# A change to a kernel

A Trainium2 kernel in raw Bass. Each change is traced through the code before it is run; then its result is given, and at the end why.

## The inputs

From the reference program:

~~~python
kernel_name = 'mk_cond_resid_d2_seqx_r2_b4e9fa'
~~~

The reference program's inputs, by name, type and shape:

~~~text
x: float32 [8, 512, 512]
cond_256: float32 [8, 128]
mask_SxS_bk1: bool [512, 512]
L0_cond_Wq: float32 [512, 512]
L0_cond_Wk: float32 [512, 512]
L0_cond_Wv: float32 [512, 512]
L0_cond_Wo: float32 [512, 512]
L0_cond_rms_scale: float32 [512]
L0_cond_Wc: float32 [1024, 128]
L0_cond_bc: float32 [1024]
L1_cond_q_right: float32 [4, 128]
L1_cond_spectral_gate: float32 [1, 1, 1, 128]
~~~

## The kernel

This version passes the check below. Parts that the changes do not touch are left out, as marked.

~~~python
from contextlib import ExitStack
import concourse.bass as bass
from concourse import mybir
ALU = mybir.AluOpType
ACT = mybir.ActivationFunctionType
AX_X = mybir.AxisListType.X
F32 = mybir.dt.float32
F32R = mybir.dt.float32r
BF16 = mybir.dt.bfloat16
U8 = mybir.dt.uint8
P = 128
B, S, E = 8, 512, 512
H, D = 16, 32
C = 128
KC = E // P
TC = S // P
HG = P // D
NG = H // HG
U = B * NG
TILES = TC * HG
N = U * TILES
RING, SLOTS = 12, HG + 1
EARLY = ((4, range(0, 3)), (5, range(3, 6)), (6, range(6, 9)))
EARLY_END = 9
SCORE_AHEAD, MASK_AHEAD, EXP_AHEAD = 7, 5, 2
SCORE_BANKS, TURN_BANKS = 3, 3
ALL, HALVES = tuple(range(TC)), ((0, 1), (2, 3))
GROUPS = [(u, ALL) for u in range(U - 2)] + [(u, half) for half in HALVES for u in (U - 2, U - 1)]
V = len(GROUPS)
ORDER = [(v, u, i, c) for v, (u, chunks) in enumerate(GROUPS) for i in range(HG) for c in chunks]
SIZE = [HG * len(chunks) for _, chunks in GROUPS]
FIRST = [sum(SIZE[:v]) for v in range(V + 1)]
KIND = ["early"] * NG + ["whole"] * (U - 2 - NG) + ["half"] * 4
GROUP_OF = {(u, c): v for v, (u, chunks) in enumerate(GROUPS) for c in chunks}
VALUES_AT = {"early": 1, "whole": 1, "half": 1}
INVERT_AT = {'early': 2, 'whole': 0, 'half': 0}
SPREAD_AT = {"half": 1}
SCALE_OUT_AT = {'early': 2, 'whole': 1, 'half': 2}
NORM_AT = {'early': 6, 'whole': 3, 'half': 4}
HI_AT = {"half": 6}
LO_AT = {'half': 6}
MASKS = {'early': (1, 1, 1, 1, 0, 4, 0, 0, 2, 2, 0, 0, 2, 0, 2, 0), 'whole': (2, 1, 1, 0, 0, 3, 1, 1, 1, 0, 2, 1, 1, 1, 1, 0), 'half': (0, 1, 2, 2, 1, 1, 1, 0)}
EXPS = {'early': (0, 4, 2, 1, 1, 2, 0, 0, 0, 1, 1, 1, 0, 1, 1, 1), 'whole': (0, 5, 2, 0, 0, 0, 2, 0, 2, 1, 0, 0, 3, 1, 0, 0), 'half': (0, 2, 1, 1, 1, 2, 0, 1)}
BY_ACT = {'early': '0111011110011001', 'whole': '0101010101010101', 'half': '01010011'}
BY_ACT = "".join(BY_ACT[kind] for kind in KIND)
CHUNKS, LATE = TC * B - 3, (TC * B - 3, TC * B - 2, TC * B - 1)
POOL_GROUPS, LATE_X = V - 5, TC * (B - 1)
PROJECT_AT = {m: [(m + NG, at) for at in (3, 4, 4, 6, 6, 8, 9, 10, 10, 12, 13, 14)] for m in range(CHUNKS - 3)}
PROJECT_AT[CHUNKS - 3] = [(V - 4, at) for at in (3, 3, 4, 4, 4, 4, 5, 5, 5, 6, 6, 7)]
# ... lines 50 to 52 left out
LATE_SHIFTS = {V - 4: (V - 4 - NG,), V - 3: (V - 3 - NG, LATE_X), V - 2: (LATE_X + 1, LATE_X + 2), V - 1: (LATE_X + 3,)}
SQUARE = {(m + NG + 1, 0): m for m in range(CHUNKS - 1)} | {(V - 1, 2): CHUNKS - 1}
RESCALE = {(m + NG + 1, 1): m for m in range(CHUNKS - 1)} | {(V - 1, 2): CHUNKS - 1}
RESIDUAL = {(m + NG + 1, 1 if m < CHUNKS - 3 else 3): m for m in range(CHUNKS - 1)} | {(V - 1, 6): CHUNKS - 1}
WARM = 10
MASKED = 1e30
QSCALE = -float(D) ** -0.5
RMS_EPS, NORM_EPS = 1e-6, 1e-8
def f32(ap):
    return ap.bitcast(F32)
class Rows:
    def __init__(self, nc, ctx, scr):
        self.q = ctx.enter_context(nc.sbuf_tensor("q_rows", [P, 2, HG, S], F32R))
        self.k = ctx.enter_context(nc.sbuf_tensor("k_rows", [P, 2, HG, S], F32R))
        self.q_in = [ctx.enter_context(nc.semaphore(f"q_in{i}")) for i in range(2)]
        self.k_in = [ctx.enter_context(nc.semaphore(f"k_in{i}")) for i in range(2)]
        self.last_k_in = ctx.enter_context(nc.semaphore("last_k_in"))
        self.scr = scr
    def load_q(self, sp, u, r):
        sp.dma_start(f32(self.q[r * D:(r + 1) * D, u % 2]),
                     self.scr["q"][u, r % 2].rearrange("(i d) t -> d i t", d=D)).then_inc(self.q_in[u % 2], 16)
    def load_k(self, sp, u, r):
        sp.dma_start(f32(self.k_of(u)[r * D:(r + 1) * D]),
                     self.scr["k"][u, r // 2].rearrange("(i d) t -> d i t", d=D)).then_inc(
                         self.last_k_in if u == U - 1 else self.k_in[u % 2], 16)
    def k_of(self, u):
        return self.last_k if u == U - 1 else self.k[:, u % 2]
class Scores:
    def __init__(self, nc, ctx, rows, mask_bias, probs, score_ps):
        self.rows, self.mask_bias, self.probs, self.ps = rows, mask_bias, probs, score_ps
        self.den = ctx.enter_context(nc.sbuf_tensor("den", [P, 2, HG, TC], F32))
        self.least = ctx.enter_context(nc.sbuf_tensor("least", [P, 32], F32))
        self.scored, self.masked, self.exped, self.turned, self.inverted, self.spread, self.passed = [
            ctx.enter_context(nc.semaphore(n))
            for n in ("scored", "masked", "exped", "turned", "inverted", "spread", "passed")]
    def score(self, pe, n):
        v, u, i, c = ORDER[n]
        if n == FIRST[v]:
            pe.wait_ge(self.rows.q_in[u % 2], 64 * (u // 2 + 1))
            if u == U - 1:
                pe.wait_ge(self.rows.last_k_in, 64)
            else:
                pe.wait_ge(self.rows.k_in[u % 2], 64 * (u // 2 + 1))
        if n >= SCORE_BANKS:
            pe.wait_ge(self.masked, n - SCORE_BANKS + 1)
        pe.matmul(self.ps[:, n % SCORE_BANKS, :], self.rows.q[:, u % 2, i, c * P:(c + 1) * P], self.rows.k_of(u)[:, i, :],
                  start=True, stop=True).then_inc(self.scored, 1)
    def mask(self, dve, n):
        v, u, i, c = ORDER[n]
        dve.wait_ge(self.scored, n + 1)
        if n >= RING:
            dve.wait_ge(self.turned, n - RING + 1)
        dve.sem_inc(self.passed, 1)
        dve.tensor_tensor_reduce(self.probs[:, n % RING, :], self.ps[:, n % SCORE_BANKS, :], self.mask_bias[:, c, :], 1.0,
                                 3e38, ALU.add, ALU.min, self.least[:, n % 32:n % 32 + 1]).then_inc(self.masked, 1)
    def exp(self, act, n):
        v, u, i, c = ORDER[n]
        act.wait_ge(self.masked, n + 1)
        if n == FIRST[v] and v >= 2:
            act.wait_ge(self.inverted, v - 1)
        act.activation(self.probs[:, n % RING, :], self.probs[:, n % RING, :], ACT.Exp,
                       bias=self.least[:, n % 32:n % 32 + 1], scale=-1.0,
                       accum_out=self.den[:, v % 2, i, c:c + 1]).then_inc(self.exped, 1)
def projections(nc, held, block, banks, xT, wT, scr, raw, setup, rows, scores, late, done, wo_hi, wo_lo, mask, condT,
                cond, wcT, bc, rms_scale, q_right, gate, mod_scr, mask_bias, rot, ident):
    with ExitStack() as ctx:
        def sb(name, shape, dt):
            return ctx.enter_context(nc.sbuf_tensor(name, shape, dt))
        def sem(name):
            return held.enter_context(nc.semaphore(name))
        x_raw = [raw[:, 0], raw[:, 1]]
        w_raw = [raw[:, 2], raw[:, 3]]
        w_hi = [sb(f"w_hi_{n}", [P, KC, E], F32R) for n in "qkv"] + [wo_hi]
        w_lo = [sb(f"w_lo_{n}", [P, KC, E], F32R) for n in "qkv"] + [wo_lo]
        x_hi = sb("x_hi", [P, 2, KC, S], F32R)
        x_lo = sb("x_lo", [P, 2, KC, S], F32R)
        qk_hi = [late[:, j, :].bitcast(F32R) for j in range(4)]
        qk_lo = [late[:, 4 + j, :].bitcast(F32R) for j in range(4)]
        v_out = sb("v_out", [P, 4, E], F32)
# ... lines 132 to 150 left out
        mod = sb("mod", [B, 2 * E], F32)
        neg_half = sb("neg_half", [P, 1], F32)
        left = w_raw[0].rearrange("p k (i d) -> p k i d", i=4)
        right = w_raw[1].rearrange("p k (j d) -> p k j d", j=4)
# ... lines 155 to 169 left out
        x_hi_ready, x_lo_ready = sem("x_hi_ready"), sem("x_lo_ready")
        v_copied = sem("v_copied")
        qk_hi_ready = sem("qk_hi_ready")
        projected, qk_lo_ready, v_stored, qk_stored, mod_stored = done
        VT, QKT = TC, 2 * NG
        TASKS = VT + QKT
        W_ORDER = (2, 0, 1, 3)
        LOADED = 16 * 8
        @block.sync
        def _(sp):
            def load_x(b, p):
                sp.dma_start(x_raw[p], xT[b].rearrange("(k p) t -> p k t", p=P)).then_inc(x_in[p], 16)
            def load_w(n):
                sp.dma_start(w_raw[n % 2], wT[W_ORDER[n]].rearrange("(k p) e -> p k e", p=P)).then_inc(w_in[n % 2], 16)
# ... lines 184 to 194 left out
            sp.dma_start(quat[:, 8:12, :], q_right.partition_broadcast(P)).then_inc(loaded, 16)
            sp.dma_start(gate_b[:, :], gate.partition_broadcast(P)).then_inc(loaded, 16)
            sp.dma_start(wc[:, :], wcT).then_inc(loaded, 16)
            sp.dma_start(bc8[:, :], bc.partition_broadcast(B)).then_inc(loaded, 16)
            sp.dma_start(rms8[:, :], rms_scale.partition_broadcast(B)).then_inc(loaded, 16)
            load_x(1, 1)
            sp.wait_ge(second_lo, KC)
            load_w(3)
            def store_v(b, c):
                sp.wait_ge(v_copied, VT * b + c + 1)
                sp.dma_start(scr["v"][b, c], v_out[:, c, :]).then_inc(v_stored[c], 16)
            def store_qk(b, which, g):
                sp.wait_ge(qk_lo_ready, QKT * b + NG * which + g + 1)
                to = scr["qk"[which]][b * NG + g]
                sp.dma_start(to[0], late[:, g, :]).then_inc(qk_stored[g], 16)
                sp.dma_start(to[1], late[:, 4 + g, :]).then_inc(qk_stored[g], 16)
            def batch(b, p, more, unit=None):
                for c in range(TC):
                    store_v(b, c)
                    if unit == 1:
                        rows.load_q(sp, 1, c)
                        rows.load_k(sp, 1, c)
                if more:
                    if not (isinstance(b, int) and b == 0):
                        sp.wait_ge(x_lo_ready, b)
                    load_x(b + 2, p)
                for which in range(2):
                    if unit == 0 and which == 1:
                        sp.wait_ge(mod_ready, 1)
                        sp.dma_start(mod_scr, mod[:, :]).then_inc(mod_stored, 16)
                        sp.wait_ge(rot_ready, 1)
                        sp.wait_ge(x_lo_ready, B - 1)
                        for g in range(2):
                            sp.wait_ge(qk_stored[g], 64)
                    for g in range(NG):
                        store_qk(b, which, g)
                        if unit == 0 and which == 1:
                            rows.load_q(sp, 0, g)
                            rows.load_k(sp, 0, g)
# ... lines 234 to 241 left out
        def _(act):
            def split_w(n):
                act.wait_ge(w_in[n % 2], 16)
                act.activation(w_hi[W_ORDER[n]][:, :, :], w_raw[n % 2], ACT.Copy).then_inc(w_hi_ready, 1)
            def split_x(b, p):
                act.wait_ge(x_in[p], 8 * (b + p))
                if not (isinstance(b, int) and b < 2):
                    act.wait_ge(projected, TASKS * (b - 1))
                act.activation(x_hi[:, p], x_raw[p], ACT.Copy).then_inc(x_hi_ready, 1)
            def batch(b, p, more, first=False, last=False):
                for c in range(VT):
                    act.wait_ge(projected, TASKS * b + c + 1)
                    if not first:
                        act.wait_ge(v_stored[c], 16 * b)
                    act.activation(v_out[:, c, :], proj[:, c, :], ACT.Copy).then_inc(v_copied, 1)
                if first:
                    split_w(2)
                for m in range(QKT):
                    act.wait_ge(projected, TASKS * b + VT + m + 1)
                    if not (first and m < 4):
                        act.wait_ge(qk_stored[m % 4], 64 * b + 32 * (m // 4))
                    act.activation(qk_hi[m % 4], proj[:, m % 4, :], ACT.Copy,
                                   scale=QSCALE if m < NG else 1.0).then_inc(qk_hi_ready, 1)
                    if first and m == NG - 1:
                        act.wait_ge(loaded, LOADED)
                        act.activation(c_sig[:, :], cT[:, :], ACT.Exp, scale=-1.0).then_inc(sig_exp, 1)
                    if m == (NG if first else 1) and more:
                        split_x(b + 1, 1 - p)
                    for after, tiles in EARLY:
                        for n in tiles if last and m == after + 1 else ():
                            scores.exp(act, n)
            act.dma_start(x_raw[0][:, 0], xT[0, 0:P, :]).then_inc(first_x_in[0], 16)
            for k in range(KC):
                act.wait_ge(first_w_in[k], 16)
                act.activation(w_hi[2][:, k], w_raw[0][:, k], ACT.Copy).then_inc(first_hi, 1)
                act.wait_ge(first_x_in[k], 16)
                act.activation(x_hi[:, 0, k], x_raw[0][:, k], ACT.Copy).then_inc(first_hi, 1)
# ... lines 279 to 288 left out
            def split_w(n):
                dve.wait_ge(w_hi_ready, n - 1)
                dve.tensor_tensor(w_lo[W_ORDER[n]][:, :, :], w_raw[n % 2], f32(w_hi[W_ORDER[n]][:, :, :]),
                                  ALU.subtract).then_inc(w_lo_ready, 1)
            def split_x(b, p):
                dve.wait_ge(x_hi_ready, b)
                dve.tensor_tensor(x_lo[:, p], x_raw[p], f32(x_hi[:, p]), ALU.subtract).then_inc(x_lo_ready, 1)
            done = [0]
            def link(ins):
                done[0] += 1
                ins.then_inc(dve_step, 1)
                dve.wait_ge(dve_step, done[0])
# ... lines 301 to 313 left out
            def batch(b, p, more, first=False, last=False):
                for m in range(QKT):
                    dve.wait_ge(qk_hi_ready, QKT * b + m + 1)
                    dve.scalar_tensor_tensor(qk_lo[m % 4], proj[:, m % 4, :], QSCALE if m < NG else 1.0,
                                             late[:, m % 4, :], ALU.mult, ALU.subtract).then_inc(qk_lo_ready, 1)
                    if first and m == NG - 1:
                        mask_and_gate()
                    if m == (NG if first else 1) and more:
                        split_x(b + 1, 1 - p)
                    if last and m == 0:
                        dve.wait_ge(rot_ready, 1)
                    for after, tiles in EARLY:
                        for n in tiles if last and m == after else ():
                            scores.mask(dve, n)
# ... lines 328 to 351 left out
        def _(pe):
            def warm():
                pe.wait_ge(warm_set, 1)
                for _ in range(WARM):
                    last = pe.matmul(banks[:, 7, :], mask_bias[:, 0, 0:P], mask_bias[:, 0, :], start=True, stop=True)
                last.then_inc(warmed, 1)
            def first_values():
                for k in range(KC):
                    for way, hi_count, lo_count in ((0, 2, 0), (1, 2, 1), (2, 2, 2)) if k < KC - 1 else ():
                        pe.wait_ge(first_hi, 2 * k + hi_count)
                        if lo_count:
                            pe.wait_ge(first_lo, 2 * k + lo_count)
                        for c in range(VT):
                            x_part, w_part = x_lo if way == 2 else x_hi, w_lo if way == 1 else w_hi
                            pe.matmul(proj[:, c, :], x_part[:, 0, k, c * P:(c + 1) * P], w_part[2][:, k, :],
                                      start=(k == 0 and way == 0), stop=False)
                pe.wait_ge(first_lo, 2 * KC)
                for c in range(VT):
                    t = slice(c * P, (c + 1) * P)
                    pe.matmul(proj[:, c, :], x_hi[:, 0, KC - 1, t], w_hi[2][:, KC - 1, :], start=False, stop=False)
                    pe.matmul(proj[:, c, :], x_hi[:, 0, KC - 1, t], w_lo[2][:, KC - 1, :], start=False, stop=False)
                    pe.matmul(proj[:, c, :], x_lo[:, 0, KC - 1, t], w_hi[2][:, KC - 1, :], start=False,
                              stop=True).then_inc(projected, 1)
            def passes(out, hi, lo, other_hi, other_lo, second=False):
                for k in range(KC):
                    if second:
                        pe.wait_ge(second_lo, k + 1)
                    pe.matmul(out, hi(k), other_hi(k), start=(k == 0), stop=False)
                    pe.matmul(out, hi(k), other_lo(k), start=False, stop=False)
                    last = pe.matmul(out, lo(k), other_hi(k), start=False, stop=(k == KC - 1))
                last.then_inc(projected, 1)
            def batch(b, p, first=False, last=False):
                if first:
                    first_values()
                for c in range(VT) if not first else ():
                    if c == 0:
                        pe.wait_ge(x_lo_ready, b)
                    pe.wait_ge(qk_lo_ready, QKT * b - 4 + c + 1)
                    t = slice(c * P, (c + 1) * P)
                    passes(proj[:, c, :], lambda k: x_hi[:, p, k, t], lambda k: x_lo[:, p, k, t],
                           lambda k: w_hi[2][:, k, :], lambda k: w_lo[2][:, k, :])
                for m in range(QKT):
                    if m < 4:
                        pe.wait_ge(v_copied, VT * b + m + 1)
                    else:
                        pe.wait_ge(qk_lo_ready, QKT * b + m - 3)
                    w = m // NG
                    if first and m == NG:
                        pe.wait_ge(w_lo_ready, 1)
                    e = slice((m % NG) * P, (m % NG + 1) * P)
                    passes(proj[:, m % 4, :], lambda k: w_hi[w][:, k, e], lambda k: w_lo[w][:, k, e],
                           lambda k: x_hi[:, p, k, :], lambda k: x_lo[:, p, k, :], second=first and m == 0)
                    for after, tiles in EARLY:
                        for n in tiles if last and m == after else ():
                            if n == 0:
                                pe.wait_ge(mod_ready, 1)
                            scores.score(pe, n)
# ... lines 409 to 421 left out
        def _(pool):
            done = [0]
            def link(ins):
                done[0] += 1
                ins.then_inc(pool_step, 1)
                pool.wait_ge(pool_step, done[0])
# ... lines 428 to 472 left out
            for i in range(4):
                last = pool.tensor_scalar(rot[:, i, i, :], rot[:, i, i, :], 1.0, 1.0, ALU.mult, ALU.add)
            last.then_inc(rot_ready, 1)
def attention(nc, held, block, banks, x, scr, rows, scores, late, late_x, done, mod_scr, out, rot, ident, wo_hi, wo_lo):
    with ExitStack() as ctx:
        def sb(name, shape, dt=F32):
            return ctx.enter_context(nc.sbuf_tensor(name, shape, dt))
        def sem(name):
            return held.enter_context(nc.semaphore(name))
        probs, den = scores.probs, scores.den
        scored, masked, exped, turned = scores.scored, scores.masked, scores.exped, scores.turned
        inverted, spread, passed = scores.inverted, scores.spread, scores.passed
        projected, qk_lo_ready, v_stored, qk_stored, mod_stored = done
        values_and_k = sb("v_sb", [P, 2, TC, E], F32R)
        v_sb = f32(values_and_k[:, :, :, :])
        turned_probs = sb("turned_probs", [P, SLOTS, TC, S])
        inv = sb("inv", [P, HG, TC])
        inv_d = sb("inv_d", [P, TC, HG, D])
        inv_T = sb("inv_T", [P, S])
        o_T = sb("o_T", [P, S])
        o_hi = sb("o_hi", [P, 2, NG, S], F32R)
        o_lo = sb("o_lo", [P, 2, NG, S], F32R)
        mod = sb("mod_b", [P, 2, 2 * E])
        x_s = late[:, 4:6, :]
        scaled = sb("scaled", [P, E])
        junk = sb("junk", [P, E], BF16)
# ... lines 499 to 505 left out
        acc = late[:, 6:8, :]
        turn_ps, value_ps, y_ps = [banks[:, j, :] for j in (0, 1, 4)], banks[:, 2, :], banks[:, 3, :]
        late_ps = banks[:, 5:8, :]
        v_in = [sem(f"v_in{i}") for i in range(2)]
        mod_in = [sem(f"mod_in{i}") for i in range(2)]
        x_in = [sem(f"xc_in{i}") for i in range(2)]
        stored = [sem(f"stored{i}") for i in range(2)]
# ... lines 513 to 526 left out
        PLACES = []
# ... lines 528 to 532 left out
        PLACE = {what: at for at, what in enumerate(PLACES)}
        def by_act(n):
            return BY_ACT[n] == "1"
        def outs(eng, n):
            return BY_ACT[:n + 1].count("1" if eng == "act" else "0")
        def turn_bank(what, n):
            return turn_ps[PLACE[what, n] % TURN_BANKS]
        def bank_free(pe, what, n):
            at = PLACE[what, n] - TURN_BANKS
            kind, n = PLACES[at] if at >= 0 else (None, 0)
            if kind == "scale":
                pe.wait_ge(scale_out, n + 1)
            elif kind == "tile" and by_act(n):
                pe.wait_ge(out_act, outs("act", n))
            elif kind == "tile":
                pe.wait_ge(out_dve, outs("dve", n))
        def span(chunks):
            return slice(chunks[0] * P, (chunks[-1] + 1) * P)
        def take_waits(eng):
            eng.sem_inc(passed, 1)
        def rotation_products(eng, to, chunk):
            return eng.tensor_tensor(to.rearrange("p j (i d) -> p j i d", i=4), rot[:, :, :, :],
                                     chunk.rearrange("p (j d) -> p j d", j=4).unsqueeze(2).to_broadcast([P, 4, 4, C]),
                                     ALU.mult)
        rows.last_k = values_and_k[:, 0]
# ... lines 558 to 564 left out
        def x_of(m):
            return late_x[:, m % TC] if m >= LATE_X else x_s[:, m % 2]
        def y_of(m):
            return y_ps if m < CHUNKS else late_ps[:, m - CHUNKS, :]
        @block.sync
        def _(sp):
            def load_unit(u):
                if u >= 2:
                    sp.wait_ge(scored, TILES * (u - 1))
                for r in range(4):
                    rows.load_q(sp, u, r)
                    if u < U - 1:
                        rows.load_k(sp, u, r)
            def load_v(b):
                if b >= 2:
                    sp.wait_ge(valued, NG * (b - 1))
                sp.dma_start(v_sb[:, b % 2], scr["v"][b].rearrange("c p e -> p c e")).then_inc(v_in[b % 2], 16)
            def load_mod(b):
                if b >= 2:
                    sp.wait_ge(summed, TC * (b - 1))
                sp.dma_start(mod[:, b % 2], mod_scr[b].partition_broadcast(P)).then_inc(mod_in[b % 2], 16)
            def load_x(b, c):
                if TC * b + c >= 2:
                    sp.wait_ge(rotated, TC * b + c - 1)
                sp.dma_start(x_s[:, c % 2], x[b, c * P:(c + 1) * P, :]).then_inc(x_in[c % 2], 16)
            def store(m):
                b, c = m // TC, m % TC
                sp.wait_ge(rotated, m + 1)
                sp.dma_start(out[b, c * P:(c + 1) * P, :], acc[:, c % 2]).then_inc(stored[c % 2], 16)
            for j in range(4):
                sp.wait_ge(v_stored[j], 16 * B)
            load_v(0)
            for j in range(4):
                sp.wait_ge(qk_stored[j], 16 * 4 * B)
            sp.wait_ge(mod_stored, 16)
            for v, (u, chunks) in enumerate(GROUPS):
                b, g = u // NG, u % NG
                if NG <= v < NG + LATE_X:
                    load_x(v // NG - 1, v % NG)
                if v >= NG + 2:
                    store(v - NG - 2)
# ... lines 606 to 608 left out
                    sp.wait_ge(valued, NG * (B - 1))
                    for r in range(4):
                        rows.load_k(sp, U - 1, r)
                if g == 0:
                    load_mod(b)
                if g == 1 and b + 1 < B:
                    load_v(b + 1)
                if v == V - 5:
                    for c in range(TC):
                        sp.dma_start(late_x[:, c], x[B - 1, c * P:(c + 1) * P, :]).then_inc(late_in[c], 16)
            store(CHUNKS - 1)
            for j, m in enumerate(LATE):
# ... lines 621 to 627 left out
        def _(pe):
# ... lines 629 to 637 left out
            def turn_scale(v):
                pe.wait_ge(spread, v + 1)
                bank_free(pe, "scale", v)
                for c in GROUPS[v][1]:
                    last = pe.transpose(turn_bank("scale", v)[:, c * P:(c + 1) * P],
                                        inv_d[:, c].rearrange("p i d -> p (i d)"), ident[:, :])
                last.then_inc(scale_turned, 1)
            def values(v, part):
# ... lines 646 to 649 left out
                if part == 0:
                    if v == 0:
                        pe.wait_ge(qk_lo_ready, 2 * NG * B)
                    pe.wait_ge(out_act, outs("act", FIRST[v + 1] - 1))
                    pe.wait_ge(out_dve, outs("dve", FIRST[v + 1] - 1))
                    if v > 0:
                        pe.wait_ge(normed if v <= POOL_GROUPS else o_ready, v)
                for i in range(HG):
                    h = HG * g + i
                    last = pe.matmul(value_ps[i * D:(i + 1) * D, cols], v_sb[:, b % 2, part, h * D:(h + 1) * D],
                                     turned_probs[:, (HG * u + i) % SLOTS, part, cols],
                                     start=(part == 0), stop=(part == TC - 1))
                if part == TC - 1:
                    last.then_inc(valued, 1)
            def project(m, part):
                b, c = m // TC, m % TC
                k, way = part // 3, part % 3
                if way == 0:
                    pe.wait_ge(o_ready, GROUP_OF[NG * b + k, c] + 1)
                if part == 0 and 0 < m < CHUNKS:
                    pe.wait_ge(scaled_ready, m)
                if part == 0 and m >= CHUNKS:
                    pe.wait_ge(masked, N)
                t = slice(c * P, (c + 1) * P)
                left = o_lo if way == 2 else o_hi
                right = wo_lo if way == 1 else wo_hi
                last = pe.matmul(y_of(m), left[:, b % 2, k, t], right[:, k, :], start=(part == 0), stop=(part == 11))
                if part == 11:
                    last.then_inc(y_ready, 1)
            for n, (v, u, i, c) in enumerate(ORDER):
                t = n - FIRST[v]
# ... lines 681 to 683 left out
                    turn_scale(v - 1)
                if EARLY_END <= n + SCORE_AHEAD < N:
                    scores.score(pe, n + SCORE_AHEAD)
                for m, places in PROJECT_AT.items():
                    for part, (group, at) in enumerate(places):
                        if FIRST[group] + at == n:
                            project(m, part)
# ... lines 691 to 705 left out
        def _(dve):
            def invert(v):
                dve.wait_ge(exped, FIRST[v + 1])
                chunks = slice(GROUPS[v][1][0], GROUPS[v][1][-1] + 1)
                if v > 0:
                    dve.wait_ge(spread, v)
                dve.reciprocal(inv[:, :, chunks], den[:, v % 2, :, chunks]).then_inc(inverted, 1)
            def move_out(n):
                v, u, i, c = ORDER[n]
                h = HG * u + i
                dve.wait_ge(turned, n + 1)
                if h >= SLOTS:
                    dve.wait_ge(valued, GROUP_OF[(h - SLOTS) // HG, c] + 1)
                dve.tensor_copy(turned_probs[:, h % SLOTS, :, c * P:(c + 1) * P],
                                turn_bank("tile", n).rearrange("p (j t) -> p j t", j=TC)).then_inc(out_dve, 1)
            def norm(v):
                cols = span(GROUPS[v][1])
                dve.wait_ge(valued, v + 1)
                dve.wait_ge(scale_out, v + 1)
                if v > 0:
                    dve.wait_ge(o_ready, v)
                to = o_T if v < POOL_GROUPS else value_ps
                dve.tensor_tensor(to[:, cols], value_ps[:, cols], inv_T[:, cols], ALU.mult).then_inc(normed, 1)
            def split_lo(v):
                u, chunks = GROUPS[v]
                b, g, cols = u // NG, u % NG, span(chunks)
                dve.wait_ge(o_hi_ready, v + 1)
                dve.tensor_tensor(o_lo[:, b % 2, g, cols], value_ps[:, cols], f32(o_hi[:, b % 2, g, cols]),
                                  ALU.subtract).then_inc(o_ready, 1)
            def rescale(m):
                b = m // TC
                if m % TC == 0:
                    dve.wait_ge(mod_in[b % 2], 16 * (b // 2 + 1))
                dve.wait_ge(squared, m + 1)
                if m > 0:
                    dve.wait_ge(summed, m)
                dve.tensor_tensor(scaled[:, :], y_of(m), mod[:, b % 2, E:], ALU.mult).then_inc(scaled_ready, 1)
            def residual(m):
                c = m % TC
                dve.wait_ge(scaled_ready, m + 1)
                dve.wait_ge(rstd_ready, m + 1)
                dve.wait_ge(shifted, m + 1)
                dve.scalar_tensor_tensor(x_of(m), scaled[:, :], rstd[:, c % 2:c % 2 + 1], x_of(m),
                                         ALU.mult, ALU.add).then_inc(summed, 1)
            def late_rescale(j):
                y = y_of(LATE[j])
                dve.wait_ge(late_squared, j + 1)
                dve.tensor_tensor(y, y, mod[:, 1, E:], ALU.mult).then_inc(late_scaled, 1)
            def late_residual(j):
                y = y_of(LATE[j])
                dve.wait_ge(late_scaled, j + 1)
                dve.wait_ge(late_rstd_ready, j + 1)
                dve.wait_ge(shifted, LATE[j] + 1)
                dve.scalar_tensor_tensor(y, y, late_rstd[:, j:j + 1], x_of(LATE[j]), ALU.mult, ALU.add).then_inc(
                    late_summed, 1)
            def late_products(j):
                dve.wait_ge(turned, N)
                dve.wait_ge(late_summed, j + 1)
                rotation_products(dve, late_mix[j], y_of(LATE[j])).then_inc(late_mixed, 1)
            for c in range(TC):
                dve.wait_ge(v_stored[c], 16 * B)
            masks = MASK_AHEAD
            for n, (v, u, i, c) in enumerate(ORDER):
                t = n - FIRST[v]
# ... lines 770 to 772 left out
                    if EARLY_END <= masks < N:
                        scores.mask(dve, masks)
                    masks += 1
                if (v, t) in RESCALE:
                    rescale(RESCALE[v, t])
                if (v, t) in RESIDUAL:
                    residual(RESIDUAL[v, t])
# ... lines 780 to 803 left out
        def _(act):
# ... lines 805 to 813 left out
            def spread_inverse(v):
                chunks = slice(GROUPS[v][1][0], GROUPS[v][1][-1] + 1)
                act.wait_ge(inverted, v + 1)
                act.wait_ge(scale_turned, v)
                act.activation(inv_d[:, chunks], inv[:, :, chunks].rearrange("p i c -> p c i").unsqueeze(3)
                               .to_broadcast([P, len(GROUPS[v][1]), HG, D]), ACT.Copy).then_inc(spread, 1)
            def move_scale(v):
                cols = span(GROUPS[v][1])
                act.wait_ge(scale_turned, v + 1)
                if v > 0:
                    act.wait_ge(normed, v)
                act.activation(inv_T[:, cols], turn_bank("scale", v)[:, cols], ACT.Copy).then_inc(scale_out, 1)
            def split_hi(v):
                u, chunks = GROUPS[v]
                b, g, cols = u // NG, u % NG, span(chunks)
                act.wait_ge(normed, v + 1)
                act.activation(o_hi[:, b % 2, g, cols], value_ps[:, cols], ACT.Copy).then_inc(o_hi_ready, 1)
# ... lines 831 to 839 left out
            def late_square(j):
                act.wait_ge(y_ready, LATE[j] + 1)
                act.wait_ge(squared, CHUNKS)
                if j > 0:
                    act.wait_ge(late_squared, j)
                act.activation(junk[:, :], y_of(LATE[j]), ACT.Square,
                               accum_out=late_sum_sq[:, j:j + 1]).then_inc(late_squared, 1)
            for c in range(TC):
                act.wait_ge(v_stored[c], 16 * B)
            exps = EXP_AHEAD
            for n, (v, u, i, c) in enumerate(ORDER):
                t = n - FIRST[v]
# ... lines 852 to 878 left out
            def spread_inverse(u):
                pool.wait_ge(inverted, u + 1)
                if u > 0:
                    pool.wait_ge(scale_turned, u)
                pool.tensor_copy(inv_d[:, :, :, :], inv[:, :, :].rearrange("p i c -> p c i").unsqueeze(3)
                                 .to_broadcast([P, TC, HG, D])).then_inc(spread, 1)
# ... lines 885 to 914 left out
            def late_rms(j):
                to = late_rstd[:, j:j + 1]
                pool.wait_ge(late_squared, j + 1)
                pool.tensor_scalar(to, late_sum_sq[:, j:j + 1], 1.0 / E, RMS_EPS, ALU.mult, ALU.add).then_inc(late_mean, 1)
                pool.wait_ge(late_mean, j + 1)
                pool.tensor_tensor(to, to, neg_half[:, :], ALU.pow).then_inc(late_rstd_ready, 1)
# ... lines 921 to 955 left out
def program(nc, x, xT, cond, condT, mask, wT, rms_scale, wcT, bc, q_right, gate, out):
    scr = {n: nc.dram_tensor(f"{n}_scratch", (B * NG, 2, P, S), F32, kind="Internal").ap() for n in "qk"}
    scr["v"] = nc.dram_tensor("v_scratch", (B, TC, P, E), F32, kind="Internal").ap()
    mod_scr = nc.dram_tensor("mod_scratch", (B, 2 * E), F32, kind="Internal").ap()
    with ExitStack() as ctx:
        wo_hi = ctx.enter_context(nc.sbuf_tensor("wo_hi", [P, KC, E], F32R))
        wo_lo = ctx.enter_context(nc.sbuf_tensor("wo_lo", [P, KC, E], F32R))
        mask_bias = ctx.enter_context(nc.sbuf_tensor("mask_bias", [P, TC, S], BF16))
        rot = ctx.enter_context(nc.sbuf_tensor("rot", [P, 4, 4, C], F32))
        ident = ctx.enter_context(nc.sbuf_tensor("ident", [P, P], F32))
        with nc.sbuf_tensor("raw", [P, 4, KC, S], F32) as raw:
            pass
        with nc.sbuf_tensor("over_q_and_k", [P, 3, KC, S], F32), nc.sbuf_tensor("late_x", [P, TC, E], F32) as late_x:
            pass
        rows = Rows(nc, ctx, scr)
        late = ctx.enter_context(nc.sbuf_tensor("late", [P, 8, 512], F32))
        with nc.sbuf_tensor("setup", [P, RING * S], F32) as setup:
            pass
        probs = ctx.enter_context(nc.sbuf_tensor("probs", [P, RING, S], F32))
        banks = ctx.enter_context(nc.psum_tensor("banks", [P, 8, 512], F32))
        scores = Scores(nc, ctx, rows, mask_bias, probs, banks[:, 8 - SCORE_BANKS:8, :])
        projected, qk_lo_ready, mod_stored = [ctx.enter_context(nc.semaphore(n))
                                              for n in ("projected", "qk_lo_ready", "mod_stored")]
        v_stored = [ctx.enter_context(nc.semaphore(f"v_stored{i}")) for i in range(4)]
        qk_stored = [ctx.enter_context(nc.semaphore(f"qk_stored{i}")) for i in range(4)]
        done = projected, qk_lo_ready, v_stored, qk_stored, mod_stored
        block = ctx.enter_context(nc.Block())
        projections(nc, ctx, block, banks, xT, wT, scr, raw, setup, rows, scores, late, done, wo_hi, wo_lo, mask,
                    condT, cond, wcT, bc, rms_scale, q_right, gate, mod_scr, mask_bias, rot, ident)
        attention(nc, ctx, block, banks, x, scr, rows, scores, late, late_x, done, mod_scr, out, rot, ident, wo_hi, wo_lo)
def kernel(**inputs):
    import numpy as np
    import concourse.bacc as bacc
    from concourse.bass_utils import run_bass_kernel_spmd
    def laid(a):
        return np.ascontiguousarray(a)
    nc = bacc.Bacc("TRN2", target_bir_lowering=False, num_devices=1)
    x, cond = np.asarray(inputs["x"]), np.asarray(inputs["cond_256"])
    arrays = {
        "x": laid(x),
        "xT": laid(x.transpose(0, 2, 1)),
        "cond": laid(cond.reshape(-1)),
        "condT": laid(cond.T),
        "mask": laid(np.asarray(inputs["mask_SxS_bk1"]).view(np.int32)),
        "wqT": laid(np.asarray(inputs["L0_cond_Wq"]).T),
        "wkT": laid(np.asarray(inputs["L0_cond_Wk"]).T),
        "wvT": laid(np.asarray(inputs["L0_cond_Wv"]).T),
        "woT": laid(np.asarray(inputs["L0_cond_Wo"]).T),
        "rms_scale": laid(inputs["L0_cond_rms_scale"]),
        "wcT": laid(np.asarray(inputs["L0_cond_Wc"]).T),
        "bc": laid(inputs["L0_cond_bc"]),
        "q_right": laid(np.asarray(inputs["L1_cond_q_right"]).reshape(-1)),
        "gate": laid(np.asarray(inputs["L1_cond_spectral_gate"]).reshape(-1)),
    }
    dram = {n: nc.dram_tensor(f"in_{n}", a.shape, mybir.dt.from_np(a.dtype), kind="ExternalInput").ap()
            for n, a in arrays.items()}
    out = nc.dram_tensor("out_0", (B, S, E), F32, kind="ExternalOutput").ap()
    program(nc, dram["x"], dram["xT"], dram["cond"], dram["condT"], dram["mask"],
            [dram["wqT"], dram["wkT"], dram["wvT"], dram["woT"]], dram["rms_scale"], dram["wcT"], dram["bc"],
            dram["q_right"], dram["gate"], out)
    r = run_bass_kernel_spmd(nc, [{f"in_{n}": a for n, a in arrays.items()}], core_ids=[0])
    return r.results[0]["out_0"]
~~~

## The check

Each version is built for the chip and then run in the instruction-level simulator with its race detector on. The run must end, and the outputs must be finite and agree with the reference within bounds. A version can fail by a data race, a semaphore race, a deadlock, NaN or inf, wrong values, a read of memory that it has not written, or a refusal by the build. The simulator fills memory that was never written with NaN and refuses most reads of bytes that still belong to an earlier tile. The race detector takes semaphore waits and drains, with what follows from them, as order. Queue order serves between TensorE's matmuls and transposes, except in the row-tile case below; on another engine it does not order a compute instruction's write after an earlier compute instruction's read, whatever the distance. It also counts as data races, when nothing orders them, two engines on one PSUM bank and 32-partition quadrant, reads included; two matmuls from different row tiles of one tiling mode into one bank and quadrant; and two Pool instructions in which different Q7 cores both read or both write the same 16 partitions, the cores being counted from each operand's start partition. A wait on an engine's compute instruction covers its earlier compute instructions. Most reads of SBUF or PSUM bytes last written under another tensor's name are refused, padding included.

## Change 1, to the kernel above

~~~diff
--- before.py
+++ after.py
@@ -33,16 +33,18 @@
 KIND = ["early"] * NG + ["whole"] * (U - 2 - NG) + ["half"] * 4
 GROUP_OF = {(u, c): v for v, (u, chunks) in enumerate(GROUPS) for c in chunks}
 VALUES_AT = {"early": 1, "whole": 1, "half": 1}
-INVERT_AT = {'early': 2, 'whole': 0, 'half': 0}
+INVERT_AT = {'early': 0, 'whole': 0, 'half': 0}
 SPREAD_AT = {"half": 1}
-SCALE_OUT_AT = {'early': 2, 'whole': 1, 'half': 2}
-NORM_AT = {'early': 6, 'whole': 3, 'half': 4}
+SCALE_OUT_AT = {'early': 1, 'whole': 1, 'half': 2}
+NORM_AT = {'early': 3, 'whole': 3, 'half': 4}
 HI_AT = {"half": 6}
 LO_AT = {'half': 6}
-MASKS = {'early': (1, 1, 1, 1, 0, 4, 0, 0, 2, 2, 0, 0, 2, 0, 2, 0), 'whole': (2, 1, 1, 0, 0, 3, 1, 1, 1, 0, 2, 1, 1, 1, 1, 0), 'half': (0, 1, 2, 2, 1, 1, 1, 0)}
-EXPS = {'early': (0, 4, 2, 1, 1, 2, 0, 0, 0, 1, 1, 1, 0, 1, 1, 1), 'whole': (0, 5, 2, 0, 0, 0, 2, 0, 2, 1, 0, 0, 3, 1, 0, 0), 'half': (0, 2, 1, 1, 1, 2, 0, 1)}
-BY_ACT = {'early': '0111011110011001', 'whole': '0101010101010101', 'half': '01010011'}
+MASKS = {'early': (2, 1, 1, 0, 0, 3, 1, 1, 1, 0, 2, 1, 1, 1, 1, 0), 'whole': (2, 1, 1, 0, 0, 3, 1, 1, 1, 0, 2, 1, 1, 1, 1, 0), 'half': (0, 1, 2, 2, 1, 1, 1, 0)}
+EXPS = {'early': (0, 5, 2, 0, 0, 0, 2, 0, 2, 1, 0, 0, 3, 1, 0, 0), 'whole': (0, 5, 2, 0, 0, 0, 2, 0, 2, 1, 0, 0, 3, 1, 0, 0), 'half': (0, 2, 1, 1, 1, 2, 0, 1)}
+BY_ACT = {'early': '0101010101010101', 'whole': '0101010101010101', 'half': '01010011'}
 BY_ACT = "".join(BY_ACT[kind] for kind in KIND)
+HELD_AT = {c: [(c, at) for at in (3, 4, 4, 6, 6, 8, 9, 10, 10, 12, 13, 14)] for c in range(TC)}
+HELD_OUT = {(c + 1, 1): c for c in range(TC)}
 CHUNKS, LATE = TC * B - 3, (TC * B - 3, TC * B - 2, TC * B - 1)
 POOL_GROUPS, LATE_X = V - 5, TC * (B - 1)
 PROJECT_AT = {m: [(m + NG, at) for at in (3, 4, 4, 6, 6, 8, 9, 10, 10, 12, 13, 14)] for m in range(CHUNKS - 3)}
@@ -113,8 +115,19 @@
         act.activation(self.probs[:, n % RING, :], self.probs[:, n % RING, :], ACT.Exp,
                        bias=self.least[:, n % 32:n % 32 + 1], scale=-1.0,
                        accum_out=self.den[:, v % 2, i, c:c + 1]).then_inc(self.exped, 1)
-def projections(nc, held, block, banks, xT, wT, scr, raw, setup, rows, scores, late, done, wo_hi, wo_lo, mask, condT,
-                cond, wcT, bc, rms_scale, q_right, gate, mod_scr, mask_bias, rot, ident):
+class Kept:
+    def __init__(self, nc, ctx):
+        def sb(name, shape, dt):
+            return ctx.enter_context(nc.sbuf_tensor(name, shape, dt))
+        self.o_hi = sb("o_hi", [P, 2, NG, S], F32R)
+        self.o_lo = sb("o_lo", [P, 2, NG, S], F32R)
+        self.values = sb("v_sb", [P, 2, TC, E], F32R)
+        self.mod = sb("mod_b", [P, 2, 2 * E], F32)
+        self.x_hi, self.x_lo = self.o_hi, self.o_lo
+        self.w_hi_q, self.w_hi_v = self.values[:, 0], self.values[:, 1]
+        self.w_lo_v = self.mod[:, :, :].rearrange("p b (k e) -> p (b k) e", e=E).bitcast(F32R)
+def projections(nc, held, block, banks, xT, wT, scr, raw, setup, rows, scores, late, kept, done, wo_hi, wo_lo, mask,
+                condT, cond, wcT, bc, rms_scale, q_right, gate, mod_scr, mask_bias, rot, ident):
     with ExitStack() as ctx:
         def sb(name, shape, dt):
             return ctx.enter_context(nc.sbuf_tensor(name, shape, dt))
@@ -122,10 +135,9 @@
             return held.enter_context(nc.semaphore(name))
         x_raw = [raw[:, 0], raw[:, 1]]
         w_raw = [raw[:, 2], raw[:, 3]]
-        w_hi = [sb(f"w_hi_{n}", [P, KC, E], F32R) for n in "qkv"] + [wo_hi]
-        w_lo = [sb(f"w_lo_{n}", [P, KC, E], F32R) for n in "qkv"] + [wo_lo]
-        x_hi = sb("x_hi", [P, 2, KC, S], F32R)
-        x_lo = sb("x_lo", [P, 2, KC, S], F32R)
+        w_hi = [kept.w_hi_q, sb("w_hi_k", [P, KC, E], F32R), kept.w_hi_v, wo_hi]
+        w_lo = [sb("w_lo_q", [P, KC, E], F32R), sb("w_lo_k", [P, KC, E], F32R), kept.w_lo_v, wo_lo]
+        x_hi, x_lo = kept.x_hi, kept.x_lo
         qk_hi = [late[:, j, :].bitcast(F32R) for j in range(4)]
         qk_lo = [late[:, 4 + j, :].bitcast(F32R) for j in range(4)]
         v_out = sb("v_out", [P, 4, E], F32)
@@ -209,9 +221,12 @@
                 sp.dma_start(to[0], late[:, g, :]).then_inc(qk_stored[g], 16)
                 sp.dma_start(to[1], late[:, 4 + g, :]).then_inc(qk_stored[g], 16)
             def batch(b, p, more, unit=None):
+                if unit == 1:
+                    sp.wait_ge(x_lo_ready, B)
                 for c in range(TC):
-                    store_v(b, c)
-                    if unit == 1:
+                    if unit != 1:
+                        store_v(b, c)
+                    else:
                         rows.load_q(sp, 1, c)
                         rows.load_k(sp, 1, c)
                 if more:
@@ -249,7 +264,8 @@
                     act.wait_ge(projected, TASKS * (b - 1))
                 act.activation(x_hi[:, p], x_raw[p], ACT.Copy).then_inc(x_hi_ready, 1)
             def batch(b, p, more, first=False, last=False):
-                for c in range(VT):
+                tiles_of_v = 0 if last else VT
+                for c in range(tiles_of_v):
                     act.wait_ge(projected, TASKS * b + c + 1)
                     if not first:
                         act.wait_ge(v_stored[c], 16 * b)
@@ -257,7 +273,7 @@
                 if first:
                     split_w(2)
                 for m in range(QKT):
-                    act.wait_ge(projected, TASKS * b + VT + m + 1)
+                    act.wait_ge(projected, TASKS * b + tiles_of_v + m + 1)
                     if not (first and m < 4):
                         act.wait_ge(qk_stored[m % 4], 64 * b + 32 * (m // 4))
                     act.activation(qk_hi[m % 4], proj[:, m % 4, :], ACT.Copy,
@@ -383,15 +399,17 @@
             def batch(b, p, first=False, last=False):
                 if first:
                     first_values()
-                for c in range(VT) if not first else ():
-                    if c == 0:
-                        pe.wait_ge(x_lo_ready, b)
+                if not first:
+                    pe.wait_ge(x_lo_ready, b)
+                for c in range(VT) if not (first or last) else ():
                     pe.wait_ge(qk_lo_ready, QKT * b - 4 + c + 1)
                     t = slice(c * P, (c + 1) * P)
                     passes(proj[:, c, :], lambda k: x_hi[:, p, k, t], lambda k: x_lo[:, p, k, t],
                            lambda k: w_hi[2][:, k, :], lambda k: w_lo[2][:, k, :])
                 for m in range(QKT):
-                    if m < 4:
+                    if m < 4 and last:
+                        pe.wait_ge(qk_lo_ready, QKT * b - 4 + m + 1)
+                    elif m < 4:
                         pe.wait_ge(v_copied, VT * b + m + 1)
                     else:
                         pe.wait_ge(qk_lo_ready, QKT * b + m - 3)
@@ -473,7 +491,8 @@
             for i in range(4):
                 last = pool.tensor_scalar(rot[:, i, i, :], rot[:, i, i, :], 1.0, 1.0, ALU.mult, ALU.add)
             last.then_inc(rot_ready, 1)
-def attention(nc, held, block, banks, x, scr, rows, scores, late, late_x, done, mod_scr, out, rot, ident, wo_hi, wo_lo):
+def attention(nc, held, block, banks, x, scr, rows, scores, late, late_x, kept, done, mod_scr, out, rot, ident, wo_hi,
+              wo_lo):
     with ExitStack() as ctx:
         def sb(name, shape, dt=F32):
             return ctx.enter_context(nc.sbuf_tensor(name, shape, dt))
@@ -483,16 +502,14 @@
         scored, masked, exped, turned = scores.scored, scores.masked, scores.exped, scores.turned
         inverted, spread, passed = scores.inverted, scores.spread, scores.passed
         projected, qk_lo_ready, v_stored, qk_stored, mod_stored = done
-        values_and_k = sb("v_sb", [P, 2, TC, E], F32R)
+        values_and_k = kept.values
         v_sb = f32(values_and_k[:, :, :, :])
         turned_probs = sb("turned_probs", [P, SLOTS, TC, S])
         inv = sb("inv", [P, HG, TC])
         inv_d = sb("inv_d", [P, TC, HG, D])
         inv_T = sb("inv_T", [P, S])
         o_T = sb("o_T", [P, S])
-        o_hi = sb("o_hi", [P, 2, NG, S], F32R)
-        o_lo = sb("o_lo", [P, 2, NG, S], F32R)
-        mod = sb("mod_b", [P, 2, 2 * E])
+        o_hi, o_lo, mod = kept.o_hi, kept.o_lo, kept.mod
         x_s = late[:, 4:6, :]
         scaled = sb("scaled", [P, E])
         junk = sb("junk", [P, E], BF16)
@@ -506,6 +523,7 @@
         acc = late[:, 6:8, :]
         turn_ps, value_ps, y_ps = [banks[:, j, :] for j in (0, 1, 4)], banks[:, 2, :], banks[:, 3, :]
         late_ps = banks[:, 5:8, :]
+        held_made, held_copied, held_stored = sem("held_made"), sem("held_copied"), sem("held_stored")
         v_in = [sem(f"v_in{i}") for i in range(2)]
         mod_in = [sem(f"mod_in{i}") for i in range(2)]
         x_in = [sem(f"xc_in{i}") for i in range(2)]
@@ -578,6 +596,8 @@
             def load_v(b):
                 if b >= 2:
                     sp.wait_ge(valued, NG * (b - 1))
+                if b == B - 1:
+                    sp.wait_ge(held_stored, 16 * TC)
                 sp.dma_start(v_sb[:, b % 2], scr["v"][b].rearrange("c p e -> p c e")).then_inc(v_in[b % 2], 16)
             def load_mod(b):
                 if b >= 2:
@@ -591,14 +611,19 @@
                 b, c = m // TC, m % TC
                 sp.wait_ge(rotated, m + 1)
                 sp.dma_start(out[b, c * P:(c + 1) * P, :], acc[:, c % 2]).then_inc(stored[c % 2], 16)
+            def store_held(c):
+                sp.wait_ge(held_copied, c + 1)
+                sp.dma_start(scr["v"][B - 1, c], scaled[:, :]).then_inc(held_stored, 16)
             for j in range(4):
-                sp.wait_ge(v_stored[j], 16 * B)
+                sp.wait_ge(v_stored[j], 16 * (B - 1))
             load_v(0)
             for j in range(4):
                 sp.wait_ge(qk_stored[j], 16 * 4 * B)
             sp.wait_ge(mod_stored, 16)
             for v, (u, chunks) in enumerate(GROUPS):
                 b, g = u // NG, u % NG
+                if 1 <= v <= NG:
+                    store_held(v - 1)
                 if NG <= v < NG + LATE_X:
                     load_x(v // NG - 1, v % NG)
                 if v >= NG + 2:
@@ -609,9 +634,13 @@
                     sp.wait_ge(valued, NG * (B - 1))
                     for r in range(4):
                         rows.load_k(sp, U - 1, r)
-                if g == 0:
+                if v == NG:
+                    sp.wait_ge(held_made, TC)
+                    load_v(1)
+                    load_mod(0)
+                if g == 0 and b > 0:
                     load_mod(b)
-                if g == 1 and b + 1 < B:
+                if g == 1 and 0 < b < B - 1:
                     load_v(b + 1)
                 if v == V - 5:
                     for c in range(TC):
@@ -661,11 +690,25 @@
                                      start=(part == 0), stop=(part == TC - 1))
                 if part == TC - 1:
                     last.then_inc(valued, 1)
+            def held_values(c, part):
+                k, way = part // 3, part % 3
+                if part == 0 and c == 0:
+                    pe.wait_ge(qk_lo_ready, 2 * NG * B)
+                if part == 0 and c > 0:
+                    pe.wait_ge(held_copied, c)
+                left = kept.x_lo if way == 2 else kept.x_hi
+                right = kept.w_lo_v if way == 1 else kept.w_hi_v
+                last = pe.matmul(y_ps, left[:, (B - 1) % 2, k, c * P:(c + 1) * P], right[:, k, :],
+                                 start=(part == 0), stop=(part == 11))
+                if part == 11:
+                    last.then_inc(held_made, 1)
             def project(m, part):
                 b, c = m // TC, m % TC
                 k, way = part // 3, part % 3
                 if way == 0:
                     pe.wait_ge(o_ready, GROUP_OF[NG * b + k, c] + 1)
+                if part == 0 and m == 0:
+                    pe.wait_ge(held_copied, TC)
                 if part == 0 and 0 < m < CHUNKS:
                     pe.wait_ge(scaled_ready, m)
                 if part == 0 and m >= CHUNKS:
@@ -684,6 +727,10 @@
                     turn_scale(v - 1)
                 if EARLY_END <= n + SCORE_AHEAD < N:
                     scores.score(pe, n + SCORE_AHEAD)
+                for held_c, places in HELD_AT.items():
+                    for part, place in enumerate(places):
+                        if place == (v, t):
+                            held_values(held_c, part)
                 for m, places in PROJECT_AT.items():
                     for part, (group, at) in enumerate(places):
                         if FIRST[group] + at == n:
@@ -732,8 +779,15 @@
                 dve.wait_ge(o_hi_ready, v + 1)
                 dve.tensor_tensor(o_lo[:, b % 2, g, cols], value_ps[:, cols], f32(o_hi[:, b % 2, g, cols]),
                                   ALU.subtract).then_inc(o_ready, 1)
+            def held_out(c):
+                dve.wait_ge(held_made, c + 1)
+                if c > 0:
+                    dve.wait_ge(held_stored, 16 * c)
+                dve.tensor_copy(scaled[:, :], y_ps).then_inc(held_copied, 1)
             def rescale(m):
                 b = m // TC
+                if m == 0:
+                    dve.wait_ge(held_stored, 16 * TC)
                 if m % TC == 0:
                     dve.wait_ge(mod_in[b % 2], 16 * (b // 2 + 1))
                 dve.wait_ge(squared, m + 1)
@@ -763,7 +817,8 @@
                 dve.wait_ge(late_summed, j + 1)
                 rotation_products(dve, late_mix[j], y_of(LATE[j])).then_inc(late_mixed, 1)
             for c in range(TC):
-                dve.wait_ge(v_stored[c], 16 * B)
+                dve.wait_ge(v_stored[c], 16 * (B - 1))
+            dve.wait_ge(mod_stored, 16)
             masks = MASK_AHEAD
             for n, (v, u, i, c) in enumerate(ORDER):
                 t = n - FIRST[v]
@@ -773,6 +828,8 @@
                     if EARLY_END <= masks < N:
                         scores.mask(dve, masks)
                     masks += 1
+                if (v, t) in HELD_OUT:
+                    held_out(HELD_OUT[v, t])
                 if (v, t) in RESCALE:
                     rescale(RESCALE[v, t])
                 if (v, t) in RESIDUAL:
@@ -845,7 +902,8 @@
                 act.activation(junk[:, :], y_of(LATE[j]), ACT.Square,
                                accum_out=late_sum_sq[:, j:j + 1]).then_inc(late_squared, 1)
             for c in range(TC):
-                act.wait_ge(v_stored[c], 16 * B)
+                act.wait_ge(v_stored[c], 16 * (B - 1))
+            act.wait_ge(mod_stored, 16)
             exps = EXP_AHEAD
             for n, (v, u, i, c) in enumerate(ORDER):
                 t = n - FIRST[v]
@@ -973,6 +1031,7 @@
             pass
         probs = ctx.enter_context(nc.sbuf_tensor("probs", [P, RING, S], F32))
         banks = ctx.enter_context(nc.psum_tensor("banks", [P, 8, 512], F32))
+        kept = Kept(nc, ctx)
         scores = Scores(nc, ctx, rows, mask_bias, probs, banks[:, 8 - SCORE_BANKS:8, :])
         projected, qk_lo_ready, mod_stored = [ctx.enter_context(nc.semaphore(n))
                                               for n in ("projected", "qk_lo_ready", "mod_stored")]
@@ -980,9 +1039,10 @@
         qk_stored = [ctx.enter_context(nc.semaphore(f"qk_stored{i}")) for i in range(4)]
         done = projected, qk_lo_ready, v_stored, qk_stored, mod_stored
         block = ctx.enter_context(nc.Block())
-        projections(nc, ctx, block, banks, xT, wT, scr, raw, setup, rows, scores, late, done, wo_hi, wo_lo, mask,
+        projections(nc, ctx, block, banks, xT, wT, scr, raw, setup, rows, scores, late, kept, done, wo_hi, wo_lo, mask,
                     condT, cond, wcT, bc, rms_scale, q_right, gate, mod_scr, mask_bias, rot, ident)
-        attention(nc, ctx, block, banks, x, scr, rows, scores, late, late_x, done, mod_scr, out, rot, ident, wo_hi, wo_lo)
+        attention(nc, ctx, block, banks, x, scr, rows, scores, late, late_x, kept, done, mod_scr, out, rot, ident, wo_hi,
+                  wo_lo)
 def kernel(**inputs):
     import numpy as np
     import concourse.bacc as bacc
~~~

### Trace

**Step 1. The hunks in order.**
- Schedule tables: every `early` entry becomes the `whole` entry. `HELD_AT` and `HELD_OUT` are new.
- `Kept`: `o_hi` and `o_lo` (16 KiB each), `v_sb` (16 KiB) and `mod_b` (8 KiB) now live in the outer context. They double as `x_hi`, `x_lo`, `w_hi_q` (`v_sb[:, 0]`), `w_hi_v` (`v_sb[:, 1]`) and `w_lo_v` (all of `mod_b`).
- Projections: the last batch's values leave SP, ACT and PE. SP gains `x_lo_ready >= B`; PE's wait for the last batch's banks becomes `qk_lo_ready`.
- Attention: semaphores `held_made`, `held_copied`, `held_stored`; PE `held_values` into `y_ps` (bank 3); DVE `held_out` into `scaled`; SP `store_held`.
- `load_v(1)` and `load_mod(0)` move to `v == NG`. `v_stored` waits drop to `16 * (B - 1)`, and ACT and DVE gain `mod_stored` waits.
- `program` creates `kept` and passes it.

**Step 2. Space.** In projections, three weight tensors (24 KiB) and `x_hi`, `x_lo` (32 KiB) leave, which is 56 KiB; `Kept` adds 16+16+16+8 = 56. In attention the same 56 KiB leave the inner stack. Both totals stand still.

**Step 3. Names.** Are any bytes read under a name that did not write them? `w_hi_v` is written and read as `v_sb`, `w_lo_v` as `mod_b`, and `x_hi` as `o_hi`. `mod_b` has 2·1024 floats, and `(b k)` merges evenly into 4 rows of 512, the shape `w_lo[2]` needs. `bitcast(F32R)` keeps the size. Each of these matmul operands remains F32R in SBUF. No name is crossed.

**Step 4. New overlays in attention.** With 56 KiB gone before both, `scaled` and later tensors lie over the same unseen projection bytes as before. `turned_probs` (40 KiB) now covers `w_hi_k`, `w_lo_q`, `w_lo_k`, `v_out` and 8 KiB more; `inv`, `inv_d`, `inv_T` and `o_T` lie over the next 6 KiB. Is a DMA still reading there? `v_out`'s stores are covered by `v_stored >= 112`, and the projection `mod` store by `dve.wait_ge(mod_stored, 16)` and ACT's equal wait. PE's weight reads precede the transposes that raise `turned`, which `move_out` awaits. DVE's own early reads come back through `masked`, `exped` and `turned`. Pool's early work is covered by DVE's `rot_ready`, and Pool's `inv_d` write waits on `inverted`. The declarations of those unseen tensors are left out; on the printed waits the overlay is ordered.

**Step 5. Counts in the last batch, b = 7.** VT = 4, QKT = 8, TASKS = 12. `projected` starts at 84; PE adds only 8, and ACT now waits for `84 + 0 + m + 1`, 85 to 92. For bank m, PE waits for `56 - 4 + m + 1`, 53 to 56, which are m = 4..7 of batch 6. DVE's `qk_lo` waited on ACT's `qk_hi_ready`, so both readers are finished. `v_copied` stops at 28, and no printed wait asks for more. `v_stored[c]` ends at 16·7 = 112, exactly what the three attention waits ask.

**Step 6. SP without `store_v`.** `load_q(sp, 1, c)` overwrites `x_raw[1]`. Formerly `v_copied` of batch 7 stood before it. Now `sp.wait_ge(x_lo_ready, B)` does, and the eighth low split follows ACT's high split. That split is issued in batch 6 and needs nothing from SP's batch 7, so no cycle arises.

**Step 7. `load_v(0)` over `w_hi_q`.** Could PE still be reading it? SP's last `store_qk` waited `qk_lo_ready >= 64`; that follows the last projection. The DMA is issued after the wait, so this is closed.

**Step 8. `held_values`.** For c = 0, parts run at t = 3, 4, 4, 6, 6, 8, 9, 10, 10, 12, 13, 14 of group 0. k = part//3 runs 0..3, way 0..2, giving hi·hi, hi·lo, lo·hi as `passes` does. Plane `(B - 1) % 2` = 1 matches batch 7's parity. Bank 3's earlier readers are closed by `qk_lo_ready >= 64`. Part 0 starts and part 11 stops; other groups in flight use other banks, so the Trainium skill's bank-wide bit clear does no harm. For c = 3, `held_copied >= 3` precedes the overwrite. `project(0, 0)` at group 4, t = 3 waits `held_copied >= 4`.

**Step 9. `held_out` and the store.** DVE at (1,1) waits `held_made >= 1`, copies bank 3 and raises `held_copied` to 1. SP at v = 1 stores. At (2,1) DVE waits `held_stored >= 16` before rewriting `scaled`; at (4,1), 48. `rescale(0)` waits for 64. The skill warns that two DMAs in flight on one semaphore can fill each other's count; here store c+1 needs `held_copied`, which needs store c complete, so only one is in flight. `load_v(7)` waits 64 before reading the scratch.

**Step 10. When are the kept operands overwritten?** `load_v(1)` and `load_mod(0)` follow `held_made >= 4`, and `load_mod(1)` follows them on SP. `o_hi[:, 1]` is first written for group 4, after `normed` and so `valued` 5, later on PE than held tile 3. `o_hi[:, 0]` replaces batch 6's inputs, used up before batch 7. `mod_in` and `v_in` counts do not change: `load_v(2)` comes at b = 1, g = 1, and `load_v(7)` at b = 6. `shift` is left out, so its `mod_in` wait cannot be quoted.

**Step 11. Deadlock?** DVE at (4,1) must not need PE past (4,3). Masks through t = 1 reach start + 5 + 3 - 1 = +7; PE scores +7 at t = 0. `held_out(3)` needs PE (3,14) and store 2, at the head of SP's v = 3. The printed `load_unit(u)` waits need `scored` for unit u-2, which PE reaches seven tiles early. PE at (v,3) then finds `held_copied`. At v = 4, SP's `store_held(3)` needs only `held_copied` 4, already due.

**Step 12. Early timing made whole.** Does `invert(0)` at (1,0) get `exped` 16? EXPS sums to 16 over a group, so 2 + 16 = 18 are out after group 0, with 5 + 16 = 21 masks. Tile 32 wants `inverted >= 1`, raised at (1,0). `outs` and `bank_free` are computed from `BY_ACT`, so they follow the new string. `PLACES` is left out.

**Step 13. Weighing.** No fault was found. The riskiest new access is `load_mod(0)` and `load_v(1)` over weights that the held projection reads, closed by `sp.wait_ge(held_made, TC)`. Next is the early reuse of unseen projection bytes, closed by the new `mod_stored` waits. What remains open is left-out code. The forecast is a pass.

Verdict before the run: it passes the check (chance of passing: 85 in 100).

### Result

The version deadlocked.

~~~text
DeadlockException: Deadlock detected!
simulate(): machine quiescent with 43 timeline(s) still parked — deadlock:
  core 0 I-13132: parked on SemWait { wait: SyncWait { sync_type: semaphore, id: 108, ant_name: Some("turned"), wait_mode: sem_ge_imm, wait_value: Some(1), wait_reg: None }, receive_overhead_ns: 35 }
  core 0 I-1612: parked on SemWait { wait: SyncWait { sync_type: semaphore, id: 106, ant_name: Some("masked"), wait_mode: sem_ge_imm, wait_value: Some(1), wait_reg: None }, receive_overhead_ns: 29 }
~~~

## Trying a fix

The message, which prints two of 43 parked timelines, has `masked` and `turned` never reaching 1: tile 0 was never masked. The change's `sp.wait_ge(x_lo_ready, B)` asks for 8. In `split_x`, the DVE waits `x_hi_ready >= b` and raises `x_lo_ready` once for each b from 1 to 7; batch 0 is split under `first_hi` and `first_lo`. The count ends at 7. SP therefore parks before batch 7's `store_qk`. ACT at m = 4 needs `qk_stored[0] >= 64 * 7 + 32`, which needs that batch's first stores, so `qk_hi_ready` stops and the DVE never reaches `mask(0)` behind m = 4. A repair can wait for the last existing split, `B - 1`, as the unit 0 branch does. Dropping the wait would leave the reuse of `x_raw[1]` without its own guard.

~~~diff
--- before.py
+++ after.py
@@ -223,5 +223,5 @@
             def batch(b, p, more, unit=None):
                 if unit == 1:
-                    sp.wait_ge(x_lo_ready, B)
+                    sp.wait_ge(x_lo_ready, B - 1)
                 for c in range(TC):
                     if unit != 1:
~~~

The seventh increment of `x_lo_ready` is batch 7's low split, which follows ACT's high split, so both readers of `x_raw[1]` are finished and SP goes on to the stores that ACT needs. Counts and space do not change. The risk is what the deadlock hid: the held-value path never ran, and overlays of left-out tensors or a left-out wait may still race. The printed waits for held values close, so a pass is likelier. Chance of passing: 77 in 100.

The patched version passed the check.

The pass confirms that seven is reachable, and the held-value path has now run in the simulator; the patched version was not run on a chip. The patch cures the fault and gives up nothing of the change. It adds no order where the unit 0 branch has run first, as the left-out calls likely arrange: SP then already holds `sp.wait_ge(x_lo_ready, B - 1)`. No other printed wait on `x_lo_ready` needs mending. The DVE lines that split batch 0 and the calls of `batch` are left out, so the count of seven is read from the printed `split_x` and PE's waits; a deadlock with 8 and a pass with 7 agree with it.

## Why change 1 failed

The rule comes from the code's own count: a wait for at least a count can end only if increments that add up to that count are issued, and batch 0 gives this semaphore none. PE's `pe.wait_ge(x_lo_ready, b)` shows the numbering, with batch 7 needing 7.

Before the change, batch 7's `store_v(b, c)` protected `x_raw[1]`. It waited for `v_copied`, which follows PE's value products and so PE's own wait for 7. A chip would hang as well, since no instruction supplies an eighth increment (not run).

The trace in hindsight. Step 6 went wrong. It closed the new wait with "the eighth low split follows ACT's high split". An eighth split was assumed, and the increments were not counted. The step had the right event in hand: the split issued in batch 6 is batch 7's, and it is the seventh.

Step 11 looked for cycles in attention, so the new projection wait was never tested for being reachable, and the forecast in step 13 inherited this. The counts in steps 5 and 12 hold on recount: `v_stored` reaches 112, and the whole-group mask and exp tables each sum to 16.

To carry over. When a change adds a semaphore wait, count every increment that can reach it over the whole run, especially where the first batch takes a separate path with other semaphores; a total of B batches need not mean B increments.
